# A change to a kernel

A Trainium2 kernel in raw Bass. Each change is traced through the code before it is run; then its result is given, and at the end why.

## The inputs

From the reference program:

~~~python
kernel_name = 'mk_gps_d1_gnn_r8_3b8bc5'
~~~

The reference program's inputs, by name, type and shape:

~~~text
x: float32 [1250, 512]
src: int32 [20000]
dst: int32 [20000]
edge_type_2: int32 [20000]
L0_gnn_basis1: float32 [30, 512, 512]
L0_gnn_att1: float32 [2, 30]
L0_gnn_gate_w1: float32 [2, 512, 1]
L0_gnn_root1: float32 [512, 512]
L0_gnn_bias1: float32 [512]
L0_gnn_basis2: float32 [30, 512, 512]
L0_gnn_att2: float32 [2, 30]
L0_gnn_gate_w2: float32 [2, 512, 1]
L0_gnn_root2: float32 [512, 512]
L0_gnn_bias2: float32 [512]
L0_mix_ln1_g: float32 [2, 512]
L0_mix_ln1_b: float32 [2, 512]
L0_mix_ln2_g: float32 [2, 512]
L0_mix_ln2_b: float32 [2, 512]
L0_mix_Wq: float32 [2, 512, 512]
L0_mix_bq: float32 [2, 512]
L0_mix_Wk: float32 [2, 512, 512]
L0_mix_bk: float32 [2, 512]
L0_mix_Wv: float32 [2, 512, 512]
L0_mix_bv: float32 [2, 512]
L0_mix_Wo: float32 [2, 512, 512]
L0_mix_bo: float32 [2, 512]
L0_mix_proj: float32 [2, 256, 64]
L0_mix_W1: float32 [2, 512, 2048]
L0_mix_b1: float32 [2, 2048]
L0_mix_W2: float32 [2, 2048, 512]
L0_mix_b2: float32 [2, 512]
L0_ffn_Wq: float32 [512, 1024]
L0_ffn_bq: float32 [1024]
L0_ffn_keys: float32 [8, 2, 256, 64]
L0_ffn_w_down: float32 [65536, 512]
L0_ffn_w_up: float32 [65536, 512]
~~~

## The kernel

This version passes the check below. Parts that the changes do not touch are left out, as marked.

~~~python
import itertools
from contextlib import ExitStack
import concourse.bass as bass
from concourse import mybir
F32 = mybir.dt.float32
I32 = mybir.dt.int32
U32 = mybir.dt.uint32
ALU = mybir.AluOpType
ACT = mybir.ActivationFunctionType
AX = mybir.AxisListType.X
ds = bass.ds
NODES, DIM, EDGES = 1250, 512, 20000
P = 125
TILES = NODES // P
# ... lines 15 to 23 left out
CELLS = RELS * NODES * NODES
# ... lines 25 to 28 left out
PKH, NKEYS, TOPK, HALF = 8, 256, 8, 64
SLOTS = PKH * TOPK
# ... lines 31 to 36 left out
def build(nc, a, out):
    with ExitStack() as ctx:
        def sb(name, shape, dt=F32):
            return ctx.enter_context(nc.sbuf_tensor(name, shape, dt))
        def sem(name):
            return ctx.enter_context(nc.semaphore(name))
# ... lines 43 to 59 left out
        ident = sb("ident", [128, 128])
# ... lines 61 to 70 left out
        qv = sb("qv", [128, 10200])
        stage = sb("stage", [128, 5120])
# ... lines 73 to 76 left out
        mv = sb("mv", [P, TILES, 2])
        rs = sb("rs", [P, 4, TILES])
        small = sb("small", [P, 408])
        psum = [ctx.enter_context(nc.psum_tensor(f"bank{i}", [128, 512], F32)) for i in range(8)]
        def view(region, at, shape, parts=128):
            n = 1
            for s in shape:
                n *= s
            v = region[0:parts, at:at + n]
            if len(shape) == 2:
                v = v.rearrange("p (a b) -> p a b", a=shape[0])
            if len(shape) == 3:
                v = v.rearrange("p (a b c) -> p a b c", a=shape[0], b=shape[1])
            return v
# ... lines 91 to 121 left out
        w2_sb = view(big, 8192, [HC, DIM])
        act_t = view(big, 16384, [HH, PT])
        WREL_B = 5100
        wrel = qv[:, :].rearrange("p (l k) -> p l k", l=2)[:, :, 0:4096].rearrange("p l (r k) -> p l r k", r=2)
        zrel = view(big, 0, [COLT, DIM], P)
        xroot = view(big, 10240, [TILES, DIM], P)
        x1 = view(big, 15360, [TILES, DIM], P)
        wflat = wreg[:, :, :].rearrange("p a b -> p (a b)")
        slabs = [region[0:P, 0:5000].rearrange("p (s c r) -> p s c r", s=2, c=COLT) for region in (wflat, qv)]
        root_sb = wflat[:, 5120:7168].rearrange("p (k n) -> p k n", k=KC)
        gx = view(stage, 0, [2, DIM], P)
        gx_t = view(stage, 1024, [2, 4 * P])
        gate = small[:, 400:404].rearrange("p (j r) -> p j r", j=2)
        keys_t = wflat[:, 4096:6144].rearrange("p (h n) -> p h n", h=PKH)
# ... lines 136 to 142 stand in the diff
        y1_t = view(stage, 512, [KC, P])
        a1_t = view(stage, 1012, [ACTS, P])
        o1 = view(stage, 3024, [DIM], P)
        o1_t = view(stage, 4048, [4 * P])
        ROW = 2 * DIM
# ... lines 148 to 154 stand in the diff
        top_v = view(qv, 3072, [PKH, 2, TOPK], P)
        top_i = qv[0:P, 3200:3328].bitcast(U32).rearrange("p (h s k) -> p h s k", h=PKH, s=2)
        top_f = view(qv, 3328, [PKH, 2, TOPK], P)
        sums = view(qv, 2048, [PKH, TOPK * TOPK], P)
        pick = view(qv, 2560, [PKH, TOPK, TOPK], P)
        best_v = view(qv, 3456, [PKH, TOPK], P)
        best_i = qv[0:P, 3520:3584].bitcast(U32).rearrange("p (h k) -> p h k", h=PKH)
        best_hi = qv[0:P, 3584:3648].bitcast(U32)
        best_lo = qv[0:P, 3648:3712].bitcast(U32)
        hi_f = view(qv, 3712, [PKH * TOPK], P)
        lo_f = view(qv, 3776, [PKH * TOPK], P)
        pick_a = view(qv, 3840, [SLOTS], P)
        pick_b = view(qv, 3904, [SLOTS], P)
        q1_t = view(qv, 3968, [KC, P])
        xrep = view(qv, 4480, [4, DIM])
        slots_of = [qv[:, 512 + SLOTS * n:512 + SLOTS * n + SLOTS].bitcast(I32) for n in range(2)]
        probs_of = [view(qv, 640 + SLOTS * n, [SLOTS]) for n in range(2)]
        inner = view(qv, 768, [SLOTS])
        slot_f = view(qv, 832, [SLOTS], P)
        slot_i = qv[0:P, 3712:3712 + SLOTS].bitcast(I32)
        prob_e = view(qv, 3776, [SLOTS], P)
        prob = view(qv, 896, [PKH, TOPK], P)
        prob_s = view(qv, 960, [PKH], P)
        iota8 = view(qv, 968, [TOPK], P)
        s_xin = sem("x_loaded")
        s_const = sem("constants_made")
        s_edge = sem("edges_loaded")
        s_cell = sem("cells_step")
        s_cellp = sem("cells_transposed")
        s_cellsb = sem("cells_t_copied")
        s_cellw = sem("cells_t_written")
        s_cellb = sem("cells_broadcast")
        s_code = sem("edge_code_made")
        s_idx = sem("edge_index_made")
        s_adjz = sem("adjacency_zeroed")
        s_adj = [sem(f"group_added_{n}") for n in range(2)]
        s_sum = sem("copies_added")
        s_ln = sem("ln0_step")
        s_xnw = sem("xn_written")
        s_att = sem("att_loaded")
        s_h = sem("h_stored_and_loaded")
        s_q = sem("q_stored_and_loaded")
# ... lines 197 to 209 left out
        def rsqrt_steps(dve, s, n, src, c0, w, row=0):
# ... lines 211 to 214 left out
            nc.vector.tensor_scalar(yi, vi, -0.5, MAGIC, ALU.mult, ALU.add).then_inc(s, 1)
            n += 2
            for _ in range(NEWTON):
                yield
                dve.wait_ge(s, n)
                nc.vector.tensor_tensor(t, y, y, ALU.mult).then_inc(s, 1)
                dve.wait_ge(s, n + 1)
                nc.vector.tensor_tensor(t, t, v, ALU.mult).then_inc(s, 1)
                dve.wait_ge(s, n + 2)
                nc.vector.tensor_scalar(t, t, -0.5, 1.5, ALU.mult, ALU.add).then_inc(s, 1)
                dve.wait_ge(s, n + 3)
                nc.vector.tensor_tensor(y, y, t, ALU.mult).then_inc(s, 1)
# ... lines 227 to 234 left out
        def setup_pool():
            nc.gpsimd.memset(ident[:, :], 0.0).then_inc(s_const, 1)
# ... lines 237 to 253 left out
        def adjacency_pool(pool):
# ... lines 255 to 265 left out
            for n in range(SUMS):
                rows = slice(272 * n, min(272 * n + 272, CELLS // 1250))
                nc.gpsimd.dma_start(adj_rows[rows, :], adj_b_rows[rows, :], accum_op=ALU.add, max_dma_last_dim=5000).then_inc(s_sum, 16)
        def setup_sp(sp):
            for rows in ROWS:
                sp.dma_start(h[rows, :, :], tok(a["x"])[rows, :, :]).then_inc(s_xin, 16)
# ... lines 272 to 280 left out
            for rows in ROWS:
                sp.dma_start(tok(xn_d)[rows, :, :], h[rows, :, :]).then_inc(s_xnw, 16)
            sp.wait_ge(s_const, 7)
            for n in range(5):
                for rows, count in zip(ROWS, (112, P - 112)):
                    for zero in (adj_zero, adj_b_zero):
                        sp.dma_start(zero[n][rows, :, :], zbuf[rows, :].unsqueeze(1).to_broadcast([count, 4, CELLS // (20 * P)])).then_inc(s_adjz, 16)
            sp.wait_ge(s_adjz, 5 * 64)
            wo_load_sp(sp, 0)
        def setup_dve(dve):
# ... lines 291 to 296 left out
            nc.vector.tensor_scalar(e_f[:, 2, :], e_f[:, 2, :], 0.0, float(NODES), ALU.not_equal, ALU.mult).then_inc(s_cell, 1)
# ... lines 298 to 300 left out
            for n, row in enumerate((0, 2)):
                nc.vector.tensor_scalar(e_q[:, n, :], e_f[:, row, :], 4195.0, None, ALU.mult).then_inc(s_cell, 1)
            dve.wait_ge(s_cell, 5)
            nc.vector.tensor_scalar(e_q, e_q, 19, None, ALU.logical_shift_right).then_inc(s_cell, 1)
            nc.vector.scalar_tensor_tensor(e_f[:, 0, :], e_f[:, 2, :], float(COLT * P), e_f[:, 0, :], ALU.mult, ALU.add).then_inc(s_cell, 1)
# ... lines 306 to 308 left out
            nc.vector.tensor_tensor(e_f[:, 1, :], e_f[:, 1, :], e_f[:, 2, :], ALU.subtract).then_inc(s_cell, 1)
            dve.wait_ge(s_cell, 9)
            nc.vector.scalar_tensor_tensor(cell, e_f[:, 1, :], float(COLT * P * P - P), e_f[:, 0, :], ALU.mult, ALU.add).then_inc(s_cell, 1)
# ... lines 312 to 315 left out
            for t in range(TILES):
                nc.vector.bn_aggr(mv[:, t, :], st6[:, t, :]).then_inc(s_ln, 1)
# ... lines 318 to 320 left out
            for t in range(TILES):
                nc.vector.tensor_scalar(h[:, t, :], h[:, t, :], mv[:, t, 0:1], rs[:, 0, t:t + 1], ALU.subtract, ALU.mult).then_inc(s_ln, 1)
        def merge_dve(dve, i, first, count):
            dve.wait_ge(s_cellb, 16)
            for n in range(first, first + count):
                part = big[0:P, ds(i * 4096 + P * n, P)]
                nc.vector.scalar_tensor_tensor(part, part, cell[:, ds(i * CHUNK + n, 1)], wmask,
                                               ALU.is_equal, ALU.mult, accum_out=code[:, ds(i * CHUNK + n, 1)]).then_inc(s_code, 1)
        def edge_index_dve(dve, i):
# ... lines 330 to 335 left out
            nc.vector.tensor_tensor(trash[:, some], trash[:, some], cell[:, some], ALU.subtract).then_inc(s_idx, 1)
            dve.wait_ge(s_idx, 4 * i + 2)
            nc.vector.tensor_tensor(trash[:, some], trash[:, some], flag[:, some], ALU.mult).then_inc(s_idx, 1)
            dve.wait_ge(s_idx, 4 * i + 3)
            nc.vector.tensor_tensor(e_idx[:, some], trash[:, some], cell[:, some], ALU.add).then_inc(s_idx, 1)
        def setup_pe(pe):
# ... lines 342 to 344 left out
            nc.tensor.transpose(psum[0][0:GROUPS - 128, 128:128 + P], cell[:, 128:GROUPS], ident[0:P, 0:P]).then_inc(s_cellp, 1)
# ... lines 346 to 351 left out
        m = {name: sem("mix_" + name) for name in ADDS}
        s_comb = sem("bases_added")
        s_comb0 = sem("relation_sums_zeroed")
        s_basis = [sem(f"basis_ring_{n}") for n in range(3)]
        s_half = sem("half_bases_added")
        HRING = 4
        s_hload = [sem(f"half_basis_ring_{n}") for n in range(HRING)]
# ... lines 359 to 398 left out
        def bases_sp(sp, l=0):
# ... lines 400 to 408 left out
        def ln1_dve(dve, l):
# ... lines 410 to 413 left out
            for t in range(TILES):
                nc.vector.bn_aggr(mv[:, t, :], st6[:, t, :]).then_inc(m["stat"], 1)
# ... lines 416 to 418 left out
        def attn1_dve(dve, l):
            dve.wait_ge(m["pjT"], l * ADDS["pjT"] + 1)
            for s in range(2):
                rows = slice(64 * s, 64 * s + 64)
                nc.vector.memset(projbd[rows, FEATS * (1 - s):FEATS * (2 - s)], 0.0).then_inc(m["pjS"], 1)
                nc.vector.tensor_scalar(projbd[rows, FEATS * s:FEATS * s + FEATS], psum[7][rows, 0:FEATS], NORM, None,
                                        ALU.mult).then_inc(m["pjS"], 1)
# ... lines 426 to 492 left out
        def attn1_pe(pe, l):
# ... lines 494 to 535 left out
            def unit(i, n):
# ... lines 537 to 540 left out
                for e in range(2):
                    for s in range(2):
                        rows = slice(64 * s, 64 * s + 64)
# ... lines 544 to 590 left out
        def attn1_act(act, l):
# ... lines 592 to 598 left out
            for i in range(PAIRS + 1):
                for c in range(KC):
# ... lines 601 to 607 left out
                    if i:
                        if l == 1 and i == 3 and c == 0:
                            act.wait_ge(g_sem[1]["st"], 16 * PAIRS)
                        for s in range(2):
                            act.wait_ge(m["kmx"], l * ADDS["kmx"] + (i - 1) * 8 + 2 * c + s + 1)
                            nc.scalar.activation(kdash[:, 2 * (i - 1) + c // 2, :].rearrange("p (u e s m) -> p u e s m", u=2, e=2, s=2)[:, c % 2, :, s, :],
                                                 two(psum[unit_bank(c, s)][0:P, :]), ACT.Copy).then_inc(m["kd"], 1)
                if i + 1 < PAIRS:
                    scale(i + 1)
                if i < PAIRS:
                    act.wait_ge(m["dg_mm"], l * ADDS["dg_mm"] + i + 1)
                    nc.scalar.activation(dgs, psum[0][:, 0:2 * PT], ACT.Copy).then_inc(m["dgc"], 1)
        T_BANKS = (4, 5, 2, 3)
        def attn2_act(act, l):
# ... lines 622 to 629 left out
            for b in (1, 3):
                act.wait_ge(m["ctx_pe"], l * ADDS["ctx_pe"] + b + 1)
                nc.scalar.activation(ctx_t[:, 512 * b:512 * b + 512], psum[b][0:HD + 1, :], ACT.Copy).then_inc(m["cTa"], 1)
# ... lines 633 to 658 left out
        def attn3_dve(dve, l):
            UNITS = KC * attended(l)
            def normalize(T, b):
                dve.wait_ge(m["o_pe"], l * ADDS["o_pe"] + 2 * T + b + 1)
                got = psum[4 + b][0:P, 0:4 * (HD + 1)].rearrange("p (h d) -> p h d", h=4)
                nc.vector.reciprocal(rden[:, T % 2, 4 * b:4 * b + 4].unsqueeze(2), got[:, :, HD:HD + 1]).then_inc(m["rd"], 1)
                dve.wait_ge(m["rd"], l * ADDS["rd"] + 2 * T + b + 1)
                nc.vector.tensor_tensor(o_sb[:, T % 2, 256 * b:256 * b + 256].rearrange("p (h d) -> p h d", h=4), got[:, :, 0:HD],
                                        rden[:, T % 2, 4 * b:4 * b + 4].unsqueeze(2).to_broadcast([P, 4, HD]), ALU.mult).then_inc(m["o"], 1)
# ... lines 668 to 672 left out
            for n in range(UNITS + 10):
                if n < UNITS:
# ... lines 675 to 678 left out
                    nc.vector.scalar_tensor_tensor(qneg[:, n % 4, :], qmax[:, n % 4, :], -1.0, diag[:, T, 0, 2 * c:2 * c + 2],
                                                   ALU.mult, ALU.subtract).then_inc(m["qn"], 1)
# ... lines 681 to 697 left out
                if n >= 13 and n % 4 == 1:
                    T = (n - 13) // 4
                    dve.wait_ge(m["ln2"], l * ADDS["ln2"] + 2 * T + 1)
                    nc.vector.bn_aggr(mv[:, T, :], st6[:, T, :]).then_inc(m["ln2"], 1)
        def attn3_act(act, l):
# ... lines 703 to 705 left out
            for n in range(UNITS + 5):
# ... lines 707 to 713 left out
                if n == 1:
                    if l == 0:
                        act.wait_ge(s_idx, 4 * PAIRS)
                    for b in (1, 3):
                        act.wait_ge(m["cT_pe"], l * ADDS["cT_pe"] + b + 1)
                        to, got = context_out(b)
                        nc.scalar.activation(to, got, ACT.Copy).then_inc(m["ctx"], 1)
                if n >= 8 and n % 4 == 0:
                    T = (n - 8) // 4
                    act.wait_ge(m["oT_pe"], l * ADDS["oT_pe"] + T + 1)
                    nc.scalar.activation(o_t[:, T % 2, :], psum[3][:, 0:4 * P], ACT.Copy).then_inc(m["oT"], 1)
            if l == 0:
                act.wait_ge(m["qd_pe"], UNITS)
                for at in (0, WREL_B):
                    nc.scalar.activation(qv[:, at:at + 4096].rearrange("p (a b) -> p a b", b=128), zeros[:, :].unsqueeze(1).to_broadcast([128, 32, 128]),
                                         ACT.Copy).then_inc(s_comb0, 1)
# ... lines 730 to 803 left out
        def norm2(dve, l, i):
            dve.wait_ge(m["y2_pe"], l * ADDS["y2_pe"] + i * KC + KC)
            for j in range(2):
                nc.vector.tensor_scalar(zst[:, j, :], sq1(h[:, ds(i * 2 + j, 1), :]), sq1(mv[:, ds(i * 2 + j, 1), 0:1]), rs[:, 3, ds(i * 2 + j, 1)],
                                        ALU.subtract, ALU.mult).then_inc(m["z2"], 1)
# ... lines 809 to 815 left out
        def mlp_dve(dve):
# ... lines 817 to 823 left out
            def combine(i, blocks):
                for n in blocks:
                    dve.wait_ge(s_basis[n % BRING], i * (16 * BLOCKS // BRING) + 16 * (n // BRING) + 16)
                    dve.wait_ge(s_comb, i * (2 * BLOCKS) + 2 * n + 2 * BRING)
                    for r in range(RELS):
                        nc.vector.scalar_tensor_tensor(wrel[:, 0, r, :], wreg[:, n % BRING, :], att_b[:, 0, ds(i * BLOCKS + (r * BASES + n), 1)],
                                                       wrel[:, 0, r, :], ALU.mult, ALU.add).then_inc(s_comb, 1)
# ... lines 831 to 886 left out
        def mlp_act(act):
            ffn_scale_act(act, 0, 0)
            with act.Fori(0, PAIRS - 1) as i:
                ffn_gelu_act(act, 0, i)
                ffn_scale_act(act, 0, i + 1)
# ... lines 892 to 898 stand in the diff
        AGG_BANKS = (4, 7)
        b_g = b_v
        xin = view(stage, 2024, [2, DIM], P)
        def gcn_sp(sp, gl):
# ... lines 903 to 910 left out
            if gl == 0:
                sp.wait_ge(s_xnw, 32)
                sp.wait_ge(m["y2_pe"], KC + KC * PAIRS)
                for t in range(2):
                    sp.dma_start(gx[:, t, :], tok(xn_d)[:, t, :]).then_inc(s_gx[t], 16)
# ... lines 916 to 919 left out
            if gl == 0:
                for t in range(2, TILES):
                    sp.wait_ge(g["xT_pe"], t - 1)
                    sp.dma_start(gx[:, t % 2, :], tok(xn_d)[:, t, :]).then_inc(s_gx[t % 2], 16)
            def load_slab(t):
                flat = slabs[gl][:, t % 2, :, :].rearrange("p c r -> p (c r)")
                for rows in ROWS:
                    sp.dma_start(flat[rows, :], adj_t[t, rows, :]).then_inc(s_slab[gl][t % 2], 16)
# ... lines 928 to 949 left out
        def gcn_turn_pe(pe, gl, t):
            g = g_sem[gl]
            if gl == 0:
                pe.wait_ge(s_gx[t % 2], 16 * (t // 2) + 16)
# ... lines 954 to 957 left out
            for k in range(KC):
                rows = gx[:, t % 2, 128 * k:128 * k + 128] if gl == 0 else x1[:, t, 128 * k:128 * k + 128]
# ... lines 960 to 1006 left out
        def gcn_act(act, gl):
            g = g_sem[gl]
            def turned(t):
                act.wait_ge(g["xT_pe"], t + 1)
                nc.scalar.activation(gx_t[:, t % 2, :], psum[t % 2][:, 0:4 * P], ACT.Copy).then_inc(g["xT"], 1)
# ... lines 1012 to 1031 left out
        def half_bases_dve(dve, first, count):
            for n in range(first, first + count):
# ... lines 1034 to 1037 left out
                for r in range(RELS):
                    to = wrel[:, 1, r, at:at + 1024]
                    nc.vector.scalar_tensor_tensor(to, half_ring[n % HRING], att_b[:, 1, r * BASES + n // 2:r * BASES + n // 2 + 1], to,
                                                   ALU.mult, ALU.add).then_inc(s_half, 1)
# ... lines 1042 to 1064 left out
        p_w, p_keys, p_keysT, p_keysS, p_res, p_h, p_ln, p_x, p_xT_pe, p_xT, p_q_pe, p_q, p_s_pe, p_top, p_exp, p_slots, p_dot, p_diag, p_up, p_out = (
            sem("mem_" + n) for n in ("weights keys keysT_pe keys_placed residual_in h ln x xT_pe xT q_pe q s_pe top exp slots dots_done "
                                      "weights_placed rows_added taken").split())
        f_z, f_y_pe, f_y, f_f1_pe, f_f1, f_f2_pe, f_h = (sem("ffn1_" + n) for n in "z y_pe y f1_pe f1 f2_pe h".split())
        late_from = {name: ADDS[name] + held + PRE * count for name, held, count in (
# ... lines 1070 to 1077 stand in the diff
        QB = 4
        LN3 = 2 + RSQ
        LN4 = 2 + RSQ
# ... lines 1081 to 1087 stand in the diff
        QUERY_AT = [4 + hh - hh // 2 for hh in range(PKH)]
        SCORE_AT = [10 + 4 * hh for hh in range(PKH)]
        SEARCH_AT = SCORE_AT[0] + 1
# ... lines 1091 to 1097 stand in the diff
        LATE_DVE = [2, 5, 8, 10, 11, 16, 22, 22, 23, 24, 25, 25, 26, 26] + [61, 61, 62, 62, 63, 63, 63, 63, 63]
        LATE_ACT = [2, 4, 5, 7, 8, 10, 11, 13, 18, 28] + [0] * HC
        def landed(t, s):
            return 16 * ((t * SLOTS + s) // RING + 1)
        def column(s):
            return SLOTS // 4 * (s % 4) + s // 4
        def place(t, s):
            return (t * SLOTS + s) % RING
        def h_of(T):
            return h[:, T % HBUFS, :]
        def pieces():
            out = [("f1", n) for n in range(3)]
            for k in range(HC):
                out.append(("f2", k))
                if k + 3 < HC:
                    out.append(("f1", k + 3))
# ... lines 1114 to 1119 stand in the diff
                    for e in range(4):
                        sp.dma_start(to[WIDE * e:WIDE * e + count, 16 * g:16 * g + 16],
                                     what[WIDE * g:WIDE * g + count, 16 * e:16 * e + 16]).then_inc(done, 16)
            def slots_spread(t):
                sp.wait_ge(p_found, 2 * t + 1)
# ... lines 1125 to 1127 left out
                sp.wait_ge(p_found, 2 * t + 2)
                if t:
                    sp.wait_ge(p_probs, SPREAD * t)
                spread(probs_of[t % 2], prob_e, p_probs)
# ... lines 1132 to 1139 left out
            sp.wait_ge(g_sem[1]["st"], 16 * PAIRS)
            sp.dma_start(res_p, tok(res_d)[:, 0, :]).then_inc(p_res, 16)
            sp.wait_ge(s_q, 16 * (TILES - PRE))
            sp.dma_start(q1_t.rearrange("p c n -> p (c n)"), q_d[PRE]).then_inc(s_q, 16)
# ... lines 1144 to 1149 stand in the diff
                    sp.wait_ge(p_h, t + 2)
                    sp.dma_start(res_p, tok(res_d)[:, t + 2, :]).then_inc(p_res, 16)
                if t:
                    sp.wait_ge(p_out, t)
                    sp.dma_start(tok(out)[:, t - 1, :], acc).then_inc(s_out, 16)
                    if t + 3 < TILES:
                        sp.wait_ge(s_h, 16 * t)
                        sp.dma_start(h_of(t + 3), tok(h_d)[:, t + 3, :]).then_inc(s_h, 16)
                if t + 3 < TILES:
                    sp.wait_ge(m["qd_pe"], late_from["qd_pe"] + KC * (t + 1))
                    sp.wait_ge(s_q, 16 * (TILES - PRE) + 16 * (t + 1))
# ... lines 1161 to 1166 stand in the diff
        def mem_pool(pool):
            pool.wait_ge(m["hat"], ATTENDED)
            pool.wait_ge(s_h, 16)
            for t in range(TILES):
                pool.wait_ge(p_slots, SPREAD * (t + 1))
                for s in range(SLOTS):
                    if t * SLOTS + s >= RING:
                        pool.wait_ge(p_up, t * SLOTS + s - RING + 1)
# ... lines 1175 to 1177 left out
        def mem_pe(pe):
# ... lines 1179 to 1181 left out
            def keys_turn():
                pe.wait_ge(p_keys, 16 * 2 * PKH)
                pe.wait_ge(f_f1, HC)
                for u in range(2 * PKH):
                    mm = nc.tensor.transpose(psum[KEY_BANKS[u // 4]][:, 128 * (u % 4):128 * (u % 4) + 128], keys_st[:, u, :], ident[:, :])
                mm.then_inc(p_keysT, 1)
                pe.wait_ge(p_keysS, 4)
                pe.wait_ge(p_w, 32)
            def front(t):
                pe.wait_ge(p_x, t + 1)
# ... lines 1192 to 1198 stand in the diff
                for hh in range(PKH):
                    if hh == QB and gelus[0]:
                        pe.wait_ge(f_f1, gelus[0])
                    for k in range(KC):
# ... lines 1203 to 1206 left out
                    yield
                asked[0] = PKH * (t + 1)
                for hh in range(PKH):
                    pe.wait_ge(p_q, t * PKH + hh + 1)
# ... lines 1211 to 1217 stand in the diff
                    mm.then_inc(p_s_pe, 1)
                    yield
            def attend(T):
                k4 = KC * (T - PRE)
# ... lines 1222 to 1228 left out
                def turn(u):
# ... lines 1230 to 1234 left out
                    for q in range(4):
                        mm = nc.tensor.transpose(psum[2][:, P * q:P * q + P], qfeat[:, u % 2, 128 * q:128 * q + 128], ident[0:P, 0:P])
# ... lines 1237 to 1316 left out
            def row(t, s):
# ... lines 1318 to 1320 left out
                nc.tensor.matmul(psum[7][WIDE * g:WIDE * g + WIDE, :], wsel[:, s % DRING, :], ring[place(t, s)][:, DIM:ROW], start=(s < 4), stop=(s >= SLOTS - 4),
                                 skip_group_check=True).then_inc(p_up, 1)
            def late(n):
                if n >= 0 and n % 4 == 3:
# ... lines 1325 to 1341 stand in the diff
            second = mlp(1)
            for _ in range(8):
                next(second)
            ahead = front(0)
            for _ in range(1 + PKH):
                next(ahead)
            for _ in range(PKH):
                next(ahead)
                for _ in range(3):
# ... lines 1351 to 1369 stand in the diff
                        next(later, None)
                    late(t * SLOTS + s - LAG)
                for _ in ahead:
                    pass
                for _ in later:
                    pass
            for n in range(LAG):
                late(TILES * SLOTS - LAG + n)
        def mem_act(act):
            def attend(T):
# ... lines 1380 to 1395 left out
                nc.scalar.activation(o1_t, psum[2][:, 0:4 * P], ACT.Copy).then_inc(m["oT"], 1)
# ... lines 1397 to 1407 left out
            def turned(t):
                act.wait_ge(p_xT_pe, t + 1)
                nc.scalar.activation(xl_t, psum[0][:, 0:4 * P], ACT.Copy).then_inc(p_xT, 1)
            def biased(t, b):
                act.wait_ge(p_q_pe, 2 * t + b + 1)
                for hh in range(QB * b, QB * b + QB):
                    nc.scalar.activation(pq_t[:, hh, :], psum[b][:, P * (hh % QB):P * (hh % QB) + P], ACT.Identity,
                                         bias=c_bqf[:, hh:hh + 1]).then_inc(p_q, 1)
            def exps(t):
# ... lines 1417 to 1427 stand in the diff
                    act.wait_ge(p_up, t * SLOTS + s - DRING + 1)
                nc.scalar.activation(wsel[:, s % DRING, :], mask, ACT.Relu, scale=inner[:, s:s + 1]).then_inc(p_diag, 1)
            act.wait_ge(s_const, CONSTS)
            for _ in mlp(0):
                pass
            act.wait_ge(p_keysT, 1)
            act.wait_ge(p_w, 32)
            for b in range(4):
                nc.scalar.activation(keys_t[:, 2 * b:2 * b + 2, :], psum[KEY_BANKS[b]][:, :].rearrange("p (h m) -> p h m", h=2), ACT.Copy).then_inc(p_keysS, 1)
            second = mlp(1)
            for _ in range(1 + 5):
                next(second)
            turned(0)
            biased(0, 0)
            biased(0, 1)
            for _ in second:
# ... lines 1444 to 1459 stand in the diff
                        if s == QUERY_AT[QB - 1] + 1:
                            biased(t + 1, 0)
                        if s == QUERY_AT[PKH - 1] + 1:
# ... lines 1463 to 1465 left out
                    for _ in range(LATE_ACT.count(s)):
                        next(later, None)
                for _ in later:
                    pass
        TOPN = 4 * PKH + 2 + 2 * PKH + 4 + 6 + 1 + 2
        def top(dve, t):
            n = t * TOPN
            for hh in range(PKH):
                dve.wait_ge(p_s_pe, t * PKH + hh + 1)
                for s in range(2):
                    nc.vector.max(top_v[:, hh, s, :], psum[3 + s][0:P, 0:NKEYS]).then_inc(p_top, 1)
                n += 2
                yield
                for s in range(2):
                    dve.wait_ge(p_top, n)
                    nc.vector.max_index(top_i[:, hh, s, :], top_v[:, hh, s, :], psum[3 + s][0:P, 0:NKEYS]).then_inc(p_top, 1)
                    yield
                n += 2
            dve.wait_ge(p_top, n)
            nc.vector.tensor_copy(top_f, top_i).then_inc(p_top, 1)
            nc.vector.tensor_tensor(sums.rearrange("p h (i j) -> p h i j", i=TOPK), top_v[:, :, 0, :].unsqueeze(3).to_broadcast([P, PKH, TOPK, TOPK]),
                                    top_v[:, :, 1, :].unsqueeze(2).to_broadcast([P, PKH, TOPK, TOPK]), ALU.add).then_inc(p_top, 1)
            n += 2
            yield
            for hh in range(PKH):
                dve.wait_ge(p_top, n)
                nc.vector.max(best_v[:, hh, :], sums[:, hh, :]).then_inc(p_top, 1)
# ... lines 1493 to 1495 left out
            dve.wait_ge(p_top, n)
            nc.vector.tensor_tensor(prob, best_v, best_v[:, :, 0:1].to_broadcast([P, PKH, TOPK]), ALU.subtract).then_inc(p_exp, 1)
            for hh in range(PKH):
                nc.vector.max_index(best_i[:, hh, :], best_v[:, hh, :], sums[:, hh, :]).then_inc(p_top, 1)
# ... lines 1500 to 1503 left out
            dve.wait_ge(p_top, n)
            nc.vector.tensor_scalar(best_hi, bi, 3, None, ALU.logical_shift_right).then_inc(p_top, 1)
            nc.vector.tensor_scalar(best_lo, bi, 7, None, ALU.bitwise_and).then_inc(p_top, 1)
            n += 2
            dve.wait_ge(p_top, n)
            nc.vector.tensor_copy(hi_f, best_hi).then_inc(p_top, 1)
            nc.vector.tensor_copy(lo_f, best_lo).then_inc(p_top, 1)
            n += 2
            yield
            for s, (where, got) in enumerate(((hi_f, pick_a), (lo_f, pick_b))):
                dve.wait_ge(p_top, n)
                nc.vector.tensor_tensor(pick.rearrange("p h k j -> p (h k) j"), where.unsqueeze(2).to_broadcast([P, SLOTS, TOPK]),
                                        iota8.unsqueeze(1).to_broadcast([P, SLOTS, TOPK]), ALU.is_equal).then_inc(p_top, 1)
                yield
                dve.wait_ge(p_top, n + 1)
                nc.vector.tensor_tensor(pick, pick, top_f[:, :, s, :].unsqueeze(2).to_broadcast([P, PKH, TOPK, TOPK]), ALU.mult).then_inc(p_top, 1)
                yield
                dve.wait_ge(p_top, n + 2)
                nc.vector.tensor_reduce(got, pick.rearrange("p h k j -> p (h k) j"), AX, ALU.add).then_inc(p_top, 1)
                n += 3
                yield
            dve.wait_ge(p_top, n)
            nc.vector.scalar_tensor_tensor(slot_f, pick_a, float(NKEYS), pick_b, ALU.mult, ALU.add).then_inc(p_top, 1)
            n += 1
            dve.wait_ge(p_top, n)
            nc.vector.tensor_copy(slot_i.rearrange("p (e s) -> p s e", e=4), slot_f.rearrange("p (s e) -> p s e", e=4)).then_inc(p_found, 1)
            yield
            dve.wait_ge(p_exp, 2 * t + 2)
            nc.vector.tensor_reduce(prob_s, prob, AX, ALU.add).then_inc(p_top, 1)
            dve.wait_ge(p_top, n + 1)
            nc.vector.reciprocal(prob_s, prob_s).then_inc(p_top, 1)
            dve.wait_ge(p_top, n + 2)
            nc.vector.tensor_tensor(prob_e.rearrange("p (e h k) -> p h k e", e=4, h=PKH), prob.rearrange("p h (k e) -> p h k e", e=4),
                                    prob_s.unsqueeze(2).unsqueeze(3).to_broadcast([P, PKH, TOPK // 4, 4]), ALU.mult).then_inc(p_found, 1)
            yield
        def mem_dve(dve):
            dve.wait_ge(m["hat"], ATTENDED)
            ln2_dve(dve, 1)
            def normed(T):
                if T:
                    dve.wait_ge(f_y_pe, T)
                nc.vector.tensor_scalar(z1, h_of(T), mv[:, T, 0:1], rs[:, 3, T:T + 1], ALU.subtract, ALU.mult).then_inc(f_z, 1)
            def attend(T):
                k = T - PRE
                def shifts(u):
# ... lines 1549 to 1552 left out
                    nc.vector.scalar_tensor_tensor(qneg[:, u, :], qmax[:, u, :], -1.0, diag[:, T, 0, 2 * u:2 * u + 2],
                                                   ALU.mult, ALU.subtract).then_inc(m["qn"], 1)
                def normalize(b):
                    dve.wait_ge(m["o_pe"], late_from["o_pe"] + 2 * k + b + 1)
                    got = psum[5][0:P, 0:4 * (HD + 1)].rearrange("p (h d) -> p h d", h=4)
                    nc.vector.reciprocal(rden[:, b, 0:4].unsqueeze(2), got[:, :, HD:HD + 1]).then_inc(m["rd"], 1)
                    dve.wait_ge(m["rd"], late_from["rd"] + 2 * k + b + 1)
                    nc.vector.tensor_tensor(o1[:, 256 * b:256 * b + 256].rearrange("p (h d) -> p h d", h=4), got[:, :, 0:HD],
                                            rden[:, b, 0:4].unsqueeze(2).to_broadcast([P, 4, HD]), ALU.mult).then_inc(m["o"], 1)
# ... lines 1562 to 1573 left out
                nc.vector.tensor_tensor(h_of(T), psum[6][0:P, :], h_of(T), ALU.add).then_inc(m["hat"], 1)
                yield
                dve.wait_ge(m["hat"], late_from["hat"] + 2 * k + 1)
                nc.vector.tensor_tensor(h_of(T), h_of(T), b_o, ALU.add).then_inc(m["hat"], 1)
                yield
                dve.wait_ge(m["hat"], late_from["hat"] + 2 * k + 2)
                nc.vector.bn_stats(st6[:, T, :], h_of(T)).then_inc(m["ln2"], 1)
                yield
                dve.wait_ge(m["ln2"], late_from["ln2"] + k * LN4 + 1)
                nc.vector.bn_aggr(mv[:, T, :], st6[:, T, :]).then_inc(m["ln2"], 1)
# ... lines 1584 to 1590 left out
            def finish(T):
                dve.wait_ge(f_f2_pe, T + 1)
                nc.vector.tensor_tensor(h_of(T), psum[5][0:P, :], h_of(T), ALU.add).then_inc(f_h, 1)
                yield
                dve.wait_ge(f_h, 2 * T + 1)
                nc.vector.tensor_tensor(h_of(T), h_of(T), b_2, ALU.add).then_inc(f_h, 1)
# ... lines 1597 to 1599 left out
                nc.vector.tensor_tensor(h_of(T), h_of(T), res_p, ALU.add).then_inc(p_h, 1)
                yield
                dve.wait_ge(p_h, T + 1)
                nc.vector.bn_stats(st6[:, T, :], h_of(T)).then_inc(p_ln, 1)
                yield
                dve.wait_ge(p_ln, T * LN3 + 1)
                nc.vector.bn_aggr(mv[:, T, :], st6[:, T, :]).then_inc(p_ln, 1)
                dve.wait_ge(p_ln, T * LN3 + 2)
                for _ in rsqrt_steps(dve, p_ln, T * LN3 + 2, mv[:, T:T + 1, 1], T, 1):
                    yield
# ... lines 1610 to 1625 stand in the diff
                if t:
                    dve.wait_ge(s_out, 16 * t)
                dve.wait_ge(p_up, (t + 1) * SLOTS)
                nc.vector.tensor_tensor(acc, psum[7][0:P, :], h_of(t), ALU.add).then_inc(p_out, 1)
# ... lines 1630 to 1640 stand in the diff
            normed(1)
            for _ in finish(0):
                pass
            dve.wait_ge(p_sel, SELS)
            norm3(0)
            for _ in top(dve, 0):
                pass
            for _ in finish(1):
                pass
            for t in range(TILES):
                ahead = top(dve, t + 1) if t + 1 < TILES else iter(())
                later = itertools.chain(attend(t + PRE), finish(t + PRE)) if t + PRE < TILES else iter(())
                for s in range(SLOTS):
# ... lines 1654 to 1658 left out
                    if SEARCH_AT <= s < TAIL_AT and (s - SEARCH_AT) % 4 < 3:
                        next(ahead, None)
                    if s >= TAIL_AT:
# ... lines 1662 to 1671 left out
        def _(sp):
# ... lines 1673 to 1682 left out
        def _(pool):
# ... lines 1684 to 1688 left out
        def _(pe):
# ... lines 1690 to 1700 left out
        def _(act):
# ... lines 1702 to 1713 left out
        def _(dve):
# ... lines 1715 to 1740 left out
~~~

## The check

Each version is built for the chip and then run in the instruction-level simulator with its race detector on. The run must end, and the outputs must be finite and agree with the reference within bounds. A version can fail by a data race, a semaphore race, a deadlock, NaN or inf, wrong values, a read of memory that it has not written, or a refusal by the build. The simulator fills memory that was never written with NaN and refuses most reads of bytes that still belong to an earlier tile.

## Change 1, to the kernel above

~~~diff
--- before.py
+++ after.py
@@ -136,7 +136,6 @@
         wqf = wflat[:, 0:4096].rearrange("p (k n) -> p k n", k=KC)
         WIDE = 32
         wsel = view(stage, 3536, [DRING, WIDE])
-        selx = view(stage, 4548, [4, 128], P)
         mask = stage[:, 3792:3792 + WIDE]
         res_p = view(stage, 1512, [DIM], P)
         z1 = view(stage, 0, [DIM], P)
@@ -148,7 +147,8 @@
         hflat = h_all[:, :, :].rearrange("p t d -> p (t d)")
         ring = [region[0:128, at + ROW * n:at + ROW * n + ROW] for region, at, count in ((qv, 6528, 3), (big, 17408, 3), (ring_more, 0, 3))
                 for n in range(count)] + [hflat[:, HBUFS * DIM + ROW * n:HBUFS * DIM + ROW * n + ROW] for n in range(3)]
-        xl = view(qv, 0, [DIM], P)
+        xl_of = [view(qv, 0, [DIM], P), view(qv, 9600, [DIM], P)]
+        xl_rows = [view(qv, 0, [DIM]), view(qv, 9600, [DIM])]
         acc = view(qv, 1024, [DIM], P)
         xl_t = view(qv, 1536, [4 * P])
         pq_t = view(qv, 2048, [PKH, P])
@@ -892,7 +892,7 @@
             ffn_gelu_act(act, 0, PAIRS - 1)
         g_names = "w b xT_pe xT gt_pe gt z_pe z r agg out xin st".split()
         g_sem = [{n: sem(f"gcn{gl}_{n}") for n in g_names[0:13 if gl else 11]} for gl in range(2)]
-        s_gx = [sem(f"gcn0_x_{j}") for j in range(2)]
+        s_gx = [sem(f"x_rows_{j}") for j in range(2)]
         s_slab = [[sem(f"gcn{gl}_slab_{j}") for j in range(2)] for gl in range(2)]
         COMB_DONE = 2 * BRING + 2 * BASES
         HALVES_DONE = 4 * BASES
@@ -1070,8 +1070,10 @@
             ("qd_pe", 0, KC), ("qm", 0, KC), ("qn", 0, KC), ("qx", 4, KC), ("qT_pe", 4, KC), ("qT", 2, KC), ("o_pe", 0, 2), ("rd", 0, 2),
             ("o", 2, 2), ("oT_pe", 0, 1), ("oT", 1, 1), ("at_pe", 0, 1), ("hat", 2, 2), ("ln2", RSQ + TOPK, 2))}
         s_row = [sem(f"mem_row_{n}") for n in range(RING)]
-        p_sel, p_found, p_probs, p_xr_pe, p_xr = (
-            sem("mem_" + n) for n in "selectors found probabilities_spread x_spread_pe x_spread".split())
+        p_sel, p_found, p_probs = (
+            sem("mem_" + n) for n in "selectors found probabilities_spread".split())
+        s_xrep = s_gx + [sem(f"x_rows_{g}") for g in (2, 3)]
+        XREP_FROM = (16 * (TILES // 2), 16 * (TILES // 2), 0, 0)
         s_out = sem("out_stored")
         keys_st = view(qv, 5592, [2 * PKH, 128])
         KEY_BANKS = (2, 3, 4, 6)
@@ -1081,7 +1083,7 @@
         F_BANKS = (2, 1)
         ATTENDED = late_from["hat"]
         LAG = 1
-        SELS = 6
+        SELS = 7
         SPREAD = 16 * 16
         X_AT = 1
         TURN_AT = 3
@@ -1091,7 +1093,6 @@
         TAIL_AT = SEARCH_AT + 4 * PKH - 1
         EXP_AT = TAIL_AT + 6
         TAKE_AT = 1
-        SPREAD_AT = [TAIL_AT + 14, TAIL_AT + 15]
         FEAT_AT = [3 * u for u in range(KC)]
         MLP_AT = 28
         LATE_PE = [0, 3, 3, 5, 6, 6, 8, 9, 9, 11, 12, 14, 17, 19, 20, 27] + [MLP_AT + n for n in range(2 * HC)]
@@ -1114,6 +1115,13 @@
             return out
         LATE_ACT[10:] = [MLP_AT + n + 1 for n, what in enumerate(pieces()) if what[0] == "f1"]
         def mem_sp(sp):
+            def x_spread(t):
+                sp.wait_ge(p_x, t + 1)
+                for g in range(4):
+                    if t:
+                        sp.wait_ge(p_dot, t * SLOTS - 3 + g)
+                    for e in range(4):
+                        sp.dma_start(xrep[WIDE * e:WIDE * e + WIDE, g, :], xl_rows[t % 2][WIDE * g:WIDE * g + WIDE, :]).then_inc(s_xrep[g], 16)
             def spread(to, what, done):
                 for g in range(4):
                     count = min(WIDE, P - WIDE * g)
@@ -1144,6 +1152,7 @@
             sp.wait_ge(p_h, 1)
             sp.dma_start(res_p, tok(res_d)[:, 1, :]).then_inc(p_res, 16)
             sp.wait_ge(s_h, 16)
+            x_spread(0)
             slots_spread(0)
             for t in range(TILES):
                 if t + 2 < TILES:
@@ -1161,6 +1170,7 @@
                     sp.dma_start(q1_t.rearrange("p c n -> p (c n)"), q_d[t + 3]).then_inc(s_q, 16)
                 if t + 1 < TILES:
                     slots_spread(t + 1)
+                    x_spread(t + 1)
             sp.wait_ge(p_out, TILES)
             sp.dma_start(tok(out)[:, TILES - 1, :], acc).then_inc(s_out, 16)
             sp.wait_ge(s_out, 16 * TILES)
@@ -1192,7 +1202,7 @@
                 if asked[0]:
                     pe.wait_ge(p_q, asked[0])
                 for k in range(KC):
-                    mm = nc.tensor.transpose(psum[0][:, P * k:P * k + P], xl[:, 128 * k:128 * k + 128], ident[0:P, 0:P])
+                    mm = nc.tensor.transpose(psum[0][:, P * k:P * k + P], xl_of[t % 2][:, 128 * k:128 * k + 128], ident[0:P, 0:P])
                 mm.then_inc(p_xT_pe, 1)
                 yield
                 pe.wait_ge(p_xT, t + 1)
@@ -1211,7 +1221,7 @@
                     if hh:
                         pe.wait_ge(p_top, t * TOPN + 4 * hh)
                     elif t:
-                        pe.wait_ge(p_xr, 4 * t)
+                        pe.wait_ge(p_top, (t - 1) * TOPN + 4 * PKH)
                     for s in range(2):
                         rows = slice(64 * s, 64 * s + 64)
                         mm = nc.tensor.matmul(psum[3 + s][0:P, 0:NKEYS], pq_t[rows, hh, :], keys_t[rows, hh, :], start=True, stop=True)
@@ -1325,17 +1335,6 @@
                     pe.wait_ge(p_diag, n + 1)
                     for s in range(4):
                         row(n // SLOTS, n % SLOTS - 3 + s)
-            def spread_x(t, g):
-                if g >= 2:
-                    pe.wait_ge(p_xr, 4 * t + g - 1)
-                nc.tensor.matmul(psum[3 + g % 2][:, :], selx[:, g, :], xl, start=True, stop=True).then_inc(p_xr_pe, 1)
-            def behind(t):
-                pe.wait_ge(p_top, t * TOPN + 4 * PKH)
-                pe.wait_ge(p_x, t + 1)
-                spread_x(t, 0)
-                yield
-                spread_x(t, 1)
-                yield
             for _ in mlp(0):
                 pass
             keys_turn()
@@ -1351,19 +1350,10 @@
                     next(second, None)
             for _ in second:
                 pass
-            pe.wait_ge(p_sel, SELS)
-            for _ in behind(0):
-                pass
             for t in range(TILES):
                 ahead = front(t + 1) if t + 1 < TILES else iter(())
-                found = behind(t + 1) if t + 1 < TILES else iter(())
                 later = itertools.chain(attend(t + PRE), mlp(t + PRE)) if t + PRE < TILES else iter(())
                 for s in range(SLOTS):
-                    if s == 0:
-                        spread_x(t, 2)
-                        spread_x(t, 3)
-                    for _ in range(SPREAD_AT.count(s)):
-                        next(found, None)
                     for _ in range((s == TURN_AT) + QUERY_AT.count(s) + SCORE_AT.count(s)):
                         next(ahead, None)
                     for _ in range(LATE_PE.count(s)):
@@ -1417,11 +1407,6 @@
                 act.wait_ge(p_exp, 2 * t + 1)
                 flat = prob.rearrange("p h k -> p (h k)")
                 nc.scalar.activation(flat, flat, ACT.Exp).then_inc(p_exp, 1)
-            def spread_x(t, g):
-                act.wait_ge(p_xr_pe, 4 * t + g + 1)
-                if t:
-                    act.wait_ge(p_dot, t * SLOTS - 3 + g)
-                nc.scalar.activation(xrep[:, g, :], psum[3 + g % 2][:, :], ACT.Copy).then_inc(p_xr, 1)
             def diag(t, s):
                 act.wait_ge(p_dot, t * SLOTS + s + 1)
                 if t * SLOTS + s >= DRING:
@@ -1444,16 +1429,10 @@
                 pass
             exps(0)
             act.wait_ge(p_sel, SELS)
-            spread_x(0, 0)
-            spread_x(0, 1)
             for t in range(TILES):
                 later = itertools.chain(attend(t + PRE), mlp(t + PRE)) if t + PRE < TILES else iter(())
-                spread_x(t, 2)
-                spread_x(t, 3)
                 for s in range(SLOTS):
                     diag(t, s)
-                    if t + 1 < TILES and s in (60, 61):
-                        spread_x(t + 1, s - 60)
                     if t + 1 < TILES:
                         if s == TURN_AT:
                             turned(t + 1)
@@ -1610,16 +1589,14 @@
                 dve.wait_ge(p_ln, T * LN3 + LN3)
                 yield
             def norm3(t):
-                if t:
-                    dve.wait_ge(p_xr_pe, 4 * t)
-                nc.vector.tensor_scalar(xl, h_of(t), mv[:, t, 0:1], rs[:, 0, t:t + 1], ALU.subtract, ALU.mult).then_inc(p_x, 1)
+                nc.vector.tensor_scalar(xl_of[t % 2], h_of(t), mv[:, t, 0:1], rs[:, 0, t:t + 1], ALU.subtract, ALU.mult).then_inc(p_x, 1)
             def dot(t, s):
                 dve.wait_ge(s_row[place(t, s)], landed(t, s))
                 if s == 0:
                     dve.wait_ge(p_slots, SPREAD * (t + 1))
                     dve.wait_ge(p_probs, SPREAD * (t + 1))
                 if s < 4:
-                    dve.wait_ge(p_xr, 4 * t + s + 1)
+                    dve.wait_ge(s_xrep[s], XREP_FROM[s] + 64 * (t + 1))
                 nc.vector.scalar_tensor_tensor(ring[place(t, s)][:, 0:DIM], ring[place(t, s)][:, 0:DIM], probs_of[t % 2][:, column(s):column(s) + 1], xrep[:, s % 4, :],
                                                ALU.mult, ALU.mult, accum_out=inner[:, s:s + 1]).then_inc(p_dot, 1)
             def take(t):
@@ -1630,11 +1607,11 @@
             dve.wait_ge(s_q, 16 * (TILES - PRE))
             for n in range(TOPK):
                 nc.vector.memset(iota8[:, n:n + 1], float(n)).then_inc(m["ln2"], 1)
+            for rows in xl_rows:
+                nc.vector.memset(rows[96:128, :], 0.0).then_inc(p_sel, 1)
             for n in range(2):
                 nc.vector.memset(slots_of[n], 0).then_inc(p_sel, 1)
                 nc.vector.memset(probs_of[n], 0.0).then_inc(p_sel, 1)
-            nc.vector.tensor_copy(selx.rearrange("p g (e m) -> p g e m", e=4),
-                                  ident[0:P, :].rearrange("p (g m) -> p g m", g=4).unsqueeze(2).to_broadcast([P, 4, 4, WIDE])).then_inc(p_sel, 1)
             nc.vector.tensor_reduce(mask, ident[:, :].rearrange("p (g m) -> p m g", g=4), AX, ALU.add).then_inc(p_sel, 1)
             dve.wait_ge(m["ln2"], ADDS["ln2"] + 2 * PRE + RSQ + TOPK)
             normed(0)
~~~

### Trace

1. Hunks in order.
   - `selx` (stage 4548) is removed.
   - `xl` becomes `xl_of`/`xl_rows` at qv 0 and qv 9600.
   - `s_gx` semaphores are renamed.
   - `p_xr_pe` and `p_xr` are removed. `s_xrep` reuses the two `s_gx` semaphores and adds two, with bases in `XREP_FROM`.
   - SELS goes from 6 to 7, and `SPREAD_AT` is removed.
   - SP gains `x_spread`, 16 DMAs per tile into `xrep`, called before the loop and after each `slots_spread(t + 1)`.
   - PE transposes from `xl_of[t % 2]`, the first score matmul of a tile waits on `p_top`, and `spread_x`/`behind` go.
   - ACT loses its `xrep` copies.
   - DVE: `norm3` loses its wait, `dot` waits on `s_xrep`, and two memsets replace the `selx` copy.

2. Ranges in qv, in words. `xl_of[0]` is 0..512 and `xl_of[1]` is 9600..10112, inside 10200. The qv part of `ring` is 6528 + 3·1024 = 9600, so it ends where the new buffer begins. `xrep` is `view(qv, 4480, [4, DIM])`, 4480..6528: g=0 at 4480, g=1 at 4992, g=2 at 5504..6016, g=3 at 6016..6528. `keys_st` is `view(qv, 5592, [2 * PKH, 128])`, 5592..7640. So `xrep` g=2 and g=3 share words 5592..6528 with `keys_st`. That overlap needs an order, taken up in step 7.

3. Rows 125..127 of the DMA source. `xl_rows[..][96:128]` is read for g=3, while `norm3` writes 125 rows. The memsets of `rows[96:128, :]` fill them first and increment `p_sel`. The count is 2 + 4 + 1 = 7 = SELS, and DVE waits for `p_sel` before `norm3(0)`. The memset on partitions 96..127 starts at a quadrant. The mapping also agrees with the old selector: partition 32e+m of `xrep[:, g]` gets token 32g+m. This closes.

4. Semaphore counts. In layer 0, `gx` is loaded by tiles 0, 2, 4, 6, 8 on `s_gx[0]` and 1, 3, 5, 7, 9 on `s_gx[1]`, 80 each. `XREP_FROM` is 16·5 = 80. Each g gets four DMAs of 16, so `dot(t, s)` for s<4 waits for 80 + 64(t+1) or 64(t+1): 144 at t=0, 720 at t=9 on the first two. That is the full count of all DMAs issued. The Trainium skill's DMA page warns that two transfers in flight can fill an intermediate count. Here the next tile's DMAs on g are issued only after `p_dot >= t*SLOTS - 3 + g`. For t=1, g=0 that is 61, meaning dots 0..60, and those passed the wait of 64 for tile 0. No mixed count arises.

5. Reuse of `xrep` and `xl`. `dot` reads `xrep[:, s % 4]`; for g the last reader of a tile is s=60+g, whose completion gives p_dot = 64(t−1)+61+g. The wait at tile t is 64t−3+g, which is the same number. `norm3(t+2)` overwrites the half used by tile t. Its DMA readers landed before `dot(t, 0..3)`, and its PE transposes precede the scores that `top(dve, t)` waited for through `p_s_pe`. With norm3(t+2) falling in tile t+1 of the DVE order, both close. Its exact place is in left-out lines, but `top(dve, t+2)` runs during that tile.

6. Score banks 3 and 4. At hh=0 of tile t, PE waits for `p_top >= (t - 1) * TOPN + 4 * PKH`. In `top`, each head adds two `max` and two `max_index`, so 32 covers the last read of those banks in tile t−1. At t=0 the banks were used by `keys_turn`, which ends with `pe.wait_ge(p_keysS, 4)`. Deadlock: SP's `x_spread(t + 1)` needs p_x and the dots of tile t; DVE needs s_xrep only for tile t+1. `take(t)` needs `s_out` at 16t, issued by SP in iteration t before that iteration's spreads. No cycle is seen.

7. Does anything order the PE reads of `keys_st` before the DMAs into `xrep` g=2,3 at t=0? The reads are the sixteen transposes of `keys_st[:, u, :]` in `keys_turn`, ending in `p_keysT`. PE order is `for _ in mlp(0): pass`, then `keys_turn()`, then `second = mlp(1)`. The new writes come from `x_spread(0)`, whose only wait is `sp.wait_ge(p_x, 1)`; with t=0 the `p_dot` wait is skipped. Just before it SP waits for `p_h >= 1` and `s_h >= 16`.

8. Following `p_x = 1` back. It is incremented by `norm3(0)`. DVE runs `normed(0)`, `normed(1)` (waits `f_y_pe >= 1`), `finish(0)`, the `p_sel` wait, then `norm3(0)`. `finish(0)` starts with `dve.wait_ge(f_f2_pe, T + 1)`, that is 1, which `mlp(0)` supplies on PE before `keys_turn` is issued. Then come h plus the bank, plus `b_2`, plus `res_p`, `bn_stats`, `bn_aggr` and the rsqrt steps, all on DVE counters. The first DVE wait that needs PE past `keys_turn` is in `top(dve, 0)` (`p_s_pe`) or `finish(1)`, both after `norm3(0)`. `p_h` comes from the same `finish(0)`. `s_h >= 16` counts stores and loads of h and involves no key transpose in the printed lines.

9. Could `keys_turn` be held late? Its own gates are `p_keys >= 256` and `f_f1 >= HC`. Nothing in the path to `p_x` waits for `p_keys`, so the loads into `keys_st` are not ordered before the `xrep` DMAs either through the printed waits. The few lines inside `finish` left out stand between the `b_2` add and the residual add, where the needed waits are on `f_h` and `p_res`.

10. How the removed code ordered this. PE's `behind(0)` came after `keys_turn`, its matmul incremented `p_xr_pe`, and ACT's `spread_x` waited for it before writing `xrep`; ACT had also waited for `p_keysT`. Both links leave with the hunks. `slots_spread(0)`, with its `p_found` wait, is behind the scores, but `x_spread(0)` is now issued ahead of it. A DMA write of words 5592..6528 on all 128 partitions can therefore meet a PE read of `keys_st` u=0..7 with no semaphore chain between them.

11. Weighing. Padding rows, counts, buffer reuse and bank gating close. The first-tile overlap of `xrep` g=2,3 with `keys_st` does not. In time the sixteen transposes may finish before the long DVE chain, so values may well be right, but the accesses remain unordered and the race detector is on. The forecast is a data race between `x_spread(0)` and `keys_turn`; corrupted keys would be a later consequence on an unlucky schedule. The residual doubt is an ordering in left-out SP or DVE lines.

Verdict before the run: it fails with a data race (chance of passing: 14 in 100).

### Result

The version failed with a data race.

~~~text
RaceCondition: Single-core race (core 0)
WRITE(qv) without proper synchronization with prior op READ(qv) which is PE instruction #2895, but this WRITE is only synchronized with PE instructions through #2894. The current op is SDMA packets on HWDGE queue of SP (qSPDynamicHW) engines 0,1,2,3,4,5,6,7,8,9,10,11,12,13,14,15 (#183 on engine 0).
Prior Instruction I-7799 :  PE Matmult wait:S[ffn1_f1]>=16 out=[dt.float32@bank2_set:[[512, 128], [1, 128]]] in=[dt.float32@ident_set:[[128, 128], [1, 128]], dt.float32@qv_set+5592:[[10200, 128], [1, 128]]] start_tensor_calc=True stop_tensor_calc=True is_transpose=True tile_size=(128, 128) tile_position=(0, 0) 
Current Instruction I-325 :  SP DMACopy out=[dt.float32@qv_set+5504:[[10200, 32], [1, 512]]] in=[dt.float32@qv_set+652800:[[10200, 32], [1, 512]]] queue=qSPDynamicHW mode=Copy oob_is_err=True cce_op=AluOpType.bypass single_packet=False ant_dge_precooked=False  update:S[x_rows_2]+=16
~~~

## Trying a fix

Steps 7 to 10 of the trace found this fault. Instruction I-325 is the `x_spread(0)` DMA into `xrep` g=2 at qv 5504, and I-7799, PE #2895, is the transpose of `keys_st` at qv 5592 into bank 2, the first of `keys_turn`.

~~~diff
--- before.py
+++ after.py
@@ -1153,4 +1153,5 @@
             sp.dma_start(res_p, tok(res_d)[:, 1, :]).then_inc(p_res, 16)
             sp.wait_ge(s_h, 16)
+            sp.wait_ge(p_keysT, 1)
             x_spread(0)
             slots_spread(0)
~~~

`p_keysT` rises once, on the last key transpose, so the wait orders all sixteen reads, and the key loads they waited for, before the `xrep` writes. No new cycle is expected: the next SP call, `slots_spread(0)`, already waits for scores issued after `keys_turn`. Later tiles follow this wait in SP order. The counts stay as traced. What remains is a second fault, for instance an earlier use of qv 9600..10112 in left-out lines. Chance of passing: 86 in 100.

The patched version passed the check.

The run confirms that the wait on `p_keysT` closes the race and that no deadlock follows in the simulator; the patched version was not run on a chip. It cures the fault and keeps the whole change. It orders somewhat more than it must: the DMAs of groups 0 and 1, whose words 4480..5504 lie below `keys_st`, now wait too. The same wait placed inside `x_spread`, ahead of group 2 at t=0, would leave those two groups free; that form was not run.

## Why change 1 failed

The deciding rule comes from the code and the message: a write over bytes that another engine reads needs a semaphore path from that read. Before the change, ACT ran `act.wait_ge(p_keysT, 1)` ahead of `spread_x`, which also waited for `p_xr_pe` from a later PE matmul. The Trainium skill's overview calls unsynchronised access a real hazard, so a chip could transpose overwritten keys. How often the timing would allow it was not measured.

The trace in hindsight. Step 7 decided it with the overlap and the missing wait, and steps 8 and 10 completed the path.

Three small errors. Step 4 says that for g=0 the dots passed "the wait of 64 for tile 0". That semaphore starts from 80, so the wait is 144, as the same step says earlier; the conclusion stands. In step 6, `keys_turn` "ends with `pe.wait_ge(p_keysS, 4)`". Its last line is `pe.wait_ge(p_w, 32)`; the bank argument still holds. Step 8 puts the adds of `finish(0)` "all on DVE counters", but `res_p` is loaded by an SP DMA that increments `p_res`, as step 9 allows; that load is no path from `keys_turn` either.

Step 8 rested partly on left-out lines of `finish`, and the result settles that they give no order. Step 9's unordered key loads rest on left-out SP lines. The message does not name them, and the added wait covers them, since the transposes follow `p_keys`. The patched version also clears the counts, padding and buffer reuse of steps 3 to 6 in the simulator.

To carry over. When a copy moves to another queue or is issued earlier, list every earlier tenant of its target bytes and find, for the first trip too, an ordering path that covers that tenant's last reads and writes.
